# A change to a kernel

A Trainium2 kernel in raw Bass. Each change is traced through the code before it is run; then its result is given, and at the end why.

## The inputs

From the reference program:

~~~python
kernel_name = 'mk_macaron_d1_jaxref_r4_230e6f'
~~~

The reference program's inputs, by name, type and shape:

~~~text
L0_attn_X: float32 [1, 4096, 256]
L0_attn_Wq: float32 [256, 256]
L0_attn_Wk: float32 [256, 256]
L0_attn_Wv: float32 [256, 256]
L0_attn_Wo: float32 [256, 256]
L0_attn_We: float32 [32, 256]
L0_ffn_w_gate: float32 [704, 256]
L0_ffn_w_up: float32 [704, 256]
L0_ffn_w_down: float32 [256, 704]
~~~

## The kernel

This version passes the check below. Parts that the changes do not touch are left out, as marked.

~~~python
from contextlib import ExitStack, contextmanager
import numpy as np
import concourse.bass as bass
from concourse import mybir
F32 = mybir.dt.float32
F32R = mybir.dt.float32r
I32 = mybir.dt.int32
ALU = mybir.AluOpType
ACT = mybir.ActivationFunctionType
AX = mybir.AxisListType
P = 128
T = 4096
TT = T // P
D = 256
KD = D // P
H = 16
DK = D // H
DE = D // 8
I = 704
HI = I // 2
IP = 768
KI = IP // P
BLK = 16
QB = 512
NQB = T // QB
KT = T // P
QT = QB // P
KB = T // 512
STEPS = H * NQB
# ... lines 30 to 34 left out
        self.eng, self.sem, self.base, self.n = eng, sem, 0, 0
# ... lines 36 to 71 left out
        self.src, self.nb, self.xn, self.step = src, nb, xn, step
# ... lines 73 to 77 left out
        chain.step(dve.tensor_reduce(q.amax, blocks_of(q.src), AX.X, ALU.max, apply_absolute_value=True))
# ... lines 79 to 93 left out
    last = []
# ... lines 95 to 98 left out
def quant_back(pool, chain, q, dst, free=None):
# ... lines 100 to 108 left out
def weights_phase(nc, sem, weights, ident, sel, x_all, x_in, stats, out_w, dram, w_saved):
    wg, wu, wd, wq, wk, wv, wo, we = weights
    with ExitStack() as ctx:
        sb = lambda name, shape, dt=F32: ctx.enter_context(nc.sbuf_tensor(name, shape, dt))
# ... lines 113 to 125 left out
        ps = [ctx.enter_context(nc.psum_tensor(f"w_ps{n}", [P, 2, 512], F32)) for n in range(4)]
# ... lines 127 to 244 left out
def ffn_phase(nc, sem, tag, x_all, norm, ident, reload, w, out, w_saved):
    stats, mean, var, tmp, rstd, root = norm
    with ExitStack() as ctx:
        sb = lambda name, shape, dt=F32: ctx.enter_context(nc.sbuf_tensor(name + tag, shape, dt))
# ... lines 249 to 281 left out
        with nc.Block() as block:
# ... lines 283 to 418 left out
            def _(pe):
# ... lines 420 to 436 left out
                def turn_h(t):
# ... lines 438 to 440 left out
                    for k in range(KI):
                        last = pe.transpose(ht_ps[:, k // 3, (k % 3) * P:(k % 3 + 1) * P], hq[:, k * P:(k + 1) * P], ident[:, :])
                    last.then_inc(ht_ready, 1)
                def down(t):
# ... lines 445 to 447 left out
                    for k in range(KI):
                        last = three_products(pe, y_ps[:, 0:D], ht_hi[:, k, :], ht_lo[:, k, :], w["d_hi"][:, k, :], w["d_lo"][:, k, :],
# ... lines 450 to 467 left out
def projection_phase(nc, sem, x_all, norm, ident, w, v_all, scratch):
    stats, mean, var, tmp, rstd, root = norm
    with ExitStack() as ctx:
        sb = lambda name, shape, dt=F32: ctx.enter_context(nc.sbuf_tensor(name, shape, dt))
# ... lines 472 to 474 left out
        xt_ps = ctx.enter_context(nc.psum_tensor("p_xt_ps", [P, KD, QB], F32))
        out_ps = ctx.enter_context(nc.psum_tensor("p_out_ps", [P, 6, 512], F32))
        chain, var_ready, root_ready, rstd_ready = sem("p_chain"), sem("p_var_ready"), sem("p_root_ready"), sem("p_rstd_ready")
        xh_ready, xt_ready, xhi_ready, xlo_ready = sem("p_xh_ready"), sem("p_xt_ready"), sem("p_xhi_ready"), sem("p_xlo_ready")
        out_ready, hi_ready, lo_ready, v_copied = sem("p_out_ready"), sem("p_hi_ready"), sem("p_lo_ready"), sem("p_v_copied")
# ... lines 480 to 487 left out
        with nc.Block() as block:
            @block.sync
            def _(sp):
                def body(b, n):
                    cols = slice(b * QB, (b + 1) * QB) if isinstance(b, int) else bass.ds(b * QB, QB)
                    for slot in range(NS):
                        sp.wait_ge(hi_ready, NS * b + slot + 1)
                        sp.wait_ge(lo_ready, NS * b + slot + 1)
                        hi, lo = s_hi[n][:, slot, :].bitcast(F32), s_lo[n][:, slot, :].bitcast(F32)
                        if slot < 4:
                            name, rows = "qk"[slot // 2], slice(slot % 2 * P, (slot % 2 + 1) * P)
                            sp.dma_start(scratch[name + "_hi"][rows, cols], hi).then_inc(saved[n], 16)
                            sp.dma_start(scratch[name + "_lo"][rows, cols], lo).then_inc(saved[n], 16)
                        else:
                            dst, parts = (scratch["c_key"], (hi, lo, hi)) if slot == 4 else (scratch["c_query"], (hi, hi, lo))
                            for i, part in enumerate(parts):
                                sp.dma_start(dst[i * DE:(i + 1) * DE, cols], part[0:DE, :]).then_inc(saved[n], 16)
# ... lines 505 to 508 left out
            def _(dve):
                link = Chain(dve, chain)
                norm_scales(dve, link, norm, var_ready, root_ready).then_inc(rstd_ready, 1)
                dve.wait_ge(rstd_ready, 1)
                def x_norm(b):
                    if not is_first(b):
                        dve.wait_ge(xt_ready, b)
                    for j in range(QT):
                        t = b * QT + j
                        last = dve.tensor_scalar(xh[:, j, :], x_all[:, t, :], mean[:, bass.ds(t, 1)], rstd[:, bass.ds(t, 1)],
                                                 ALU.subtract, ALU.mult)
                    last.then_inc(xh_ready, 1)
                def x_lo(b, n):
                    dve.wait_ge(xhi_ready, b + 1)
                    dve.tensor_tensor(xt_lo[n][:, :, :], xt_ps[:, :, :], xt_hi[n][:, :, :].bitcast(F32), ALU.subtract).then_inc(xlo_ready, 1)
                def body(b, n):
                    if not isinstance(b, int) or b >= 2:
                        dve.wait_ge(saved[n], 8 * SAVES * (b - n))
                    for i, (bank, scale, slot) in enumerate(SPLITS):
                        if i == NEXT_AFTER - 1 and has_next(b):
                            x_norm(b + 1)
                        if i == NEXT_AFTER and has_next(b):
                            x_lo(b + 1, 1 - n)
                        dve.wait_ge(hi_ready, NS * b + i + 1)
                        dve.scalar_tensor_tensor(out=s_lo[n][:, slot, :], in0=out_ps[:, bank, :], scalar=scale, in1=s_hi[n][:, slot, :].bitcast(F32),
                                                 op0=ALU.mult, op1=ALU.subtract).then_inc(lo_ready, 1)
# ... lines 535 to 538 left out
            def _(act):
                act.wait_ge(var_ready, 1)
                act.activation(root, var, ACT.Sqrt).then_inc(root_ready, 1)
                def x_hi(b, n):
                    act.wait_ge(xt_ready, b + 1)
                    if not isinstance(b, int) or b >= 2:
                        act.wait_ge(out_ready, NP * (b - 1))
                    act.activation(xt_hi[n][:, :, :], xt_ps[:, :, :], ACT.Copy).then_inc(xhi_ready, 1)
                def body(b, n):
                    if not isinstance(b, int) or b >= 2:
                        act.wait_ge(saved[n], 8 * SAVES * (b - n))
                    for i, (bank, scale, slot) in enumerate(SPLITS):
                        if i == NEXT_AFTER and has_next(b):
                            x_hi(b + 1, 1 - n)
                        act.wait_ge(out_ready, NP * b + bank + 1)
                        if slot == 5:
                            act.wait_ge(lo_ready, NS * b + 5)
                        act.activation(s_hi[n][:, slot, :], out_ps[:, bank, :], ACT.Copy, scale=scale).then_inc(hi_ready, 1)
                    for v, bank in enumerate(V_BANKS):
                        act.wait_ge(out_ready, NP * b + len(PROD) + 1 + v)
                        for i in range(2):
                            last = act.activation(v_all[:, :, b * QT + 2 * v + i, :],
                                                  out_ps[:, bank, i * D:(i + 1) * D].rearrange("p (h i) -> p h i", h=H), ACT.Copy)
                        last.then_inc(v_copied, 1)
                x_hi(0, 0)
                in_pairs(act, NQB, body)
            @block.tensor
            def _(pe):
                def turn(b):
# ... lines 568 to 570 left out
                    for k in range(KD):
                        for j in range(QT):
                            last = pe.transpose(xt_ps[:, k, j * P:(j + 1) * P], xh[:, j, k * P:(k + 1) * P], ident[:, :])
                    last.then_inc(xt_ready, 1)
                def body(b, n):
                    pe.wait_ge(xlo_ready, b + 1)
                    for name, col, bank in PROD:
                        if bank == NEXT_AFTER and has_next(b):
                            turn(b + 1)
                        if not is_first(b):
                            pe.wait_ge(lo_ready, NS * (b - 1) + SPLIT_BY[bank])
                            if bank == V_BANKS[1]:
                                pe.wait_ge(v_copied, 2 * b)
                        cols = slice(col, col + P)
                        for k in range(KD):
                            last = three_products(pe, out_ps[:, bank, :], w[name + "_hi"][:, k, cols], w[name + "_lo"][:, k, cols],
                                                  xt_hi[n][:, k, :], xt_lo[n][:, k, :], k == 0, k == KD - 1)
                        last.then_inc(out_ready, 1)
                    for v, bank in enumerate(V_BANKS):
                        if v == 1:
                            pe.wait_ge(lo_ready, NS * b + SPLIT_BY[bank])
                        for i in range(2):
                            tok = slice((2 * v + i) * P, (2 * v + i + 1) * P)
                            for k in range(KD):
                                last = three_products(pe, out_ps[:, bank, i * D:(i + 1) * D], xt_hi[n][:, k, tok], xt_lo[n][:, k, tok],
                                                      w["v_hi"][:, k, :], w["v_lo"][:, k, :], k == 0, k == KD - 1)
# ... lines 597 to 659 stand in the diff
                link = Chain(pool, filled)
                for n in range(2):
# ... lines 662 to 668 stand in the diff
                    link(pool.memset(vh[n][:, :, DK:DK + 1], 1.0))
                def load_v(n, head):
                    pool.tensor_copy(vh[n][:, :, 0:DK], v_all[:, head, :, :]).then_inc(v_ready, 1)
                load_v(0, 0)
                load_v(1, 1)
                with pool.Fori(0, H // 2 - 1) as hp:
                    for n in range(2):
                        pool.wait_ge(pv_done, V_LEAD + NG * NQB * (2 * hp + n + 1))
# ... lines 677 to 714 stand in the diff
                    for j in range(QT):
                        sp.dma_start(scratch["attended"][bass.ds(s // NQB * DK, DK), bass.ds(s % NQB * QB + j * P, P)],
                                     result[n][32 * j:32 * j + DK, :]).then_inc(stored[n], 16)
                    sp.dma_start(scratch["sums"][bass.ds(s // NQB, 1), bass.ds(s % NQB * QB, QB)].rearrange("h (j t) -> (h j) t", j=QT),
                                 result[n][DK:P:32, :]).then_inc(stored[n], 16)
                for n in range(2):
                    sp.sem_inc(stored[n], R_LEAD)
                with sp.Fori(0, H // 2) as hp:
                    for kp in range(2):
# ... lines 724 to 729 stand in the diff
                                    store(s - 1, 1)
# ... lines 731 to 839 stand in the diff
                    act.wait_ge(pv_done, V_LEAD + NG * (s + 1))
                    act.wait_ge(fin_ready, F_LEAD + s)
                    act.activation(ot[:, :], o_ps[:, :], ACT.Copy).then_inc(ot_ready, 1)
                def take_result(s, n, earlier):
                    act.wait_ge(fin_ready, F_LEAD + s + 1)
                    act.wait_ge(stored[n], R_LEAD + STORES * earlier)
                    act.activation(result[n][:, :], o_fin, ACT.Copy).then_inc(result_ready, 1)
# ... lines 847 to 866 stand in the diff
                                with act.If(unless_first):
                                    take_result(s - 1, 1 - half, u + half - 1)
                steps(act, body)
                take_sums(STEPS - 1)
# ... lines 871 to 898 stand in the diff
    with ExitStack() as ctx:
        sb = lambda name, shape, dt=F32: ctx.enter_context(nc.sbuf_tensor(name, shape, dt))
        sums, inv = sb("o_sums", [P, QB]), sb("o_inv", [P, QB])
        at, scale, at_hi, at_lo = [[sb(f"o_{part}{n}", [P, KD, QB], dt) for n in range(2)]
                                   for part, dt in [("at", F32), ("scale", F32), ("at_hi", F32R), ("at_lo", F32R)]]
        y_ps = [ctx.enter_context(nc.psum_tensor(f"o_y_ps{n}", [P, QT, D], F32)) for n in range(2)]
        reload, sums_loaded, inv_ready, inv_saved = sem("o_reload"), sem("o_sums_loaded"), sem("o_inv_ready"), sem("o_inv_saved")
        loaded, at_ready, ahi_ready, alo_ready = [sem(f"o_loaded{n}") for n in range(2)], sem("o_at_ready"), sem("o_ahi_ready"), sem("o_alo_ready")
        y_ready, x_done, stats_done = sem("o_y_ready"), sem("o_x_done"), sem("o_stats_done")
        LOADS = 16 * KD * 2
        tiled = lambda rows: rows.rearrange("h (c t) -> (h c) t", t=QB)
        with nc.Block() as block:
            @block.sync
            def _(sp):
                sp.dma_start(sums[:, :], tiled(scratch["sums"])).then_inc(sums_loaded, 16)
                for name in w_dram:
                    sp.dma_start(w[name][:, :, :].bitcast(F32), w_dram[name]).then_inc(reload, 16)
                def load_values(b, n):
                    tok = slice(b * QB, (b + 1) * QB) if isinstance(b, int) else bass.ds(b * QB, QB)
                    for k in range(KD):
                        sp.dma_start(at[n][:, k, :], scratch["attended"][k * P:(k + 1) * P, tok]).then_inc(loaded[n], 16)
                def load_scales(b, n):
                    tok = slice(b * QB, (b + 1) * QB) if isinstance(b, int) else bass.ds(b * QB, QB)
                    heads = P // DK
                    for k in range(KD):
                        src = scratch["inv_sums"][k * heads:(k + 1) * heads, tok].unsqueeze(1).to_broadcast([heads, DK, QB])
                        sp.dma_start(scale[n][:, k, :], src).then_inc(loaded[n], 16)
                def body(b, n):
                    if has_next(b):
                        if not is_first(b):
                            sp.wait_ge(alo_ready, b)
                        load_values(b + 1, 1 - n)
                        load_scales(b + 1, 1 - n)
                load_values(0, 0)
                sp.wait_ge(inv_ready, 1)
                sp.dma_start(tiled(scratch["inv_sums"]), inv[:, :]).then_inc(inv_saved, 16)
                sp.wait_ge(inv_saved, 16)
                load_scales(0, 0)
                in_pairs(sp, NQB, body)
# ... lines 938 to 940 left out
            def _(act):
                def at_top(b, n):
                    act.wait_ge(at_ready, b + 1)
                    if not isinstance(b, int) or b >= 2:
                        act.wait_ge(y_ready, b - 1)
                    act.activation(at_hi[n][:, :, :], at[n][:, :, :], ACT.Copy).then_inc(ahi_ready, 1)
                in_pairs(act, NQB, at_top)
            @block.tensor
            def _(pe):
                pe.wait_ge(reload, 16 * len(w_dram))
                def body(b, n):
                    pe.wait_ge(alo_ready, b + 1)
                    if not isinstance(b, int) or b >= 2:
                        pe.wait_ge(x_done, b - 1)
                    for j in range(QT):
                        tok = slice(j * P, (j + 1) * P)
                        for k in range(KD):
                            last = three_products(pe, y_ps[n][:, j, :], at_hi[n][:, k, tok], at_lo[n][:, k, tok], w["o_hi"][:, k, :], w["o_lo"][:, k, :],
                                                  k == 0, k == KD - 1)
                    last.then_inc(y_ready, 1)
                in_pairs(pe, NQB, body)
            @block.vector
            def _(dve):
                def divide(b, n):
                    dve.wait_ge(loaded[n], LOADS * (b // 2 + 1) if isinstance(b, int) else LOADS // 2 * (b - n) + LOADS)
                    dve.tensor_tensor(at[n][:, :, :], at[n][:, :, :], scale[n][:, :, :], ALU.mult).then_inc(at_ready, 1)
                def split(b, n):
                    dve.wait_ge(ahi_ready, b + 1)
                    dve.tensor_tensor(at_lo[n][:, :, :], at[n][:, :, :], at_hi[n][:, :, :].bitcast(F32), ALU.subtract).then_inc(alo_ready, 1)
                def body(b, n):
                    if has_next(b):
                        divide(b + 1, 1 - n)
                    dve.wait_ge(y_ready, b + 1)
                    xb = x_all[:, b * QT:(b + 1) * QT, :] if isinstance(b, int) else x_all[:, bass.ds(b * QT, QT), :]
                    dve.tensor_tensor(xb, y_ps[n][:, :, :], xb, ALU.add).then_inc(x_done, 1)
                    if has_next(b):
                        split(b + 1, 1 - n)
                    dve.wait_ge(x_done, b + 1)
                    for j in range(QT):
                        dve.bn_stats(stats[:, b * QT + j, :], x_all[:, b * QT + j, :]).then_inc(stats_done, 1)
# ... lines 981 to 984 left out
                in_pairs(dve, NQB, body)
                dve.wait_ge(stats_done, TT)
def macaron_kernel(nc, x, wq, wk, wv, wo, we, w_gate, w_up, w_down, out):
    with ExitStack() as ctx:
        sem = lambda name: ctx.enter_context(nc.semaphore(name))
        def sbufs(stack, shapes):
            return {name: stack.enter_context(nc.sbuf_tensor(name, shape, dt)) for name, (shape, dt) in shapes.items()}
        FFN_W = {"gu_hi": ([P, KD, 2 * I], F32R), "gu_lo": ([P, KD, 2 * I], F32R), "d_hi": ([P, KI, D], F32R), "d_lo": ([P, KI, D], F32R)}
        OUT_W = {"o_hi": ([P, KD, D], F32R), "o_lo": ([P, KD, D], F32R)}
        ATTN_W = {f"{n}_{part}": ([P, KD, P if n == "e" else D], F32R) for n in "qkve" for part in ("hi", "lo")}
        dram = {name: nc.dram_tensor("saved_" + name, shape, F32, kind="Internal").ap() for name, (shape, dt) in {**FFN_W, **OUT_W}.items()}
        scratch = {name: nc.dram_tensor("scratch_" + name, [rows, T], F32, kind="Internal").ap()
                   for name, rows in [("q_hi", D), ("q_lo", D), ("k_hi", D), ("k_lo", D), ("c_key", 3 * DE), ("c_query", 3 * DE),
                                      ("attended", D), ("sums", H), ("inv_sums", H)]}
        keep = sbufs(ctx, {"x_all": ([P, TT, D], F32), "ident": ([P, P], F32), "sel": ([P, 32], F32), "stats": ([P, TT, 6], F32),
                           "mean": ([P, TT], F32), "var": ([P, TT], F32), "tmp": ([P, TT], F32), "rstd": ([P, TT], F32), "root": ([P, TT], F32)})
        x_all, ident, sel = keep["x_all"], keep["ident"], keep["sel"]
        norm = (keep["stats"], *(keep[n][:, :] for n in ("mean", "var", "tmp", "rstd", "root")))
        w_saved, ffn_reload = sem("w_saved"), sem("ffn_reload")
        with ExitStack() as values:
            v_all = values.enter_context(nc.sbuf_tensor("v_all", [P, H, TT, DK], F32))
            with ExitStack() as attn_w:
                w = sbufs(attn_w, ATTN_W)
                with ExitStack() as ffn_w:
                    wf, wo_split = sbufs(ffn_w, FFN_W), sbufs(ffn_w, OUT_W)
                    weights_phase(nc, sem, (w_gate, w_up, w_down, wq, wk, wv, wo, we), ident, sel, x_all, x, keep["stats"],
# ... lines 1011 to 1017 stand in the diff
            output_phase(nc, sem, x_all, norm, {n: dram[n] for n in OUT_W}, {n: wo_2[n + "_2"] for n in OUT_W}, scratch,
                         {n: dram[n] for n in FFN_W}, {n: wf_2[n + "_2"] for n in FFN_W}, ffn_reload)
            ffn_phase(nc, sem, "_2", x_all, norm, ident, (ffn_reload, 16 * len(FFN_W)), {n: wf_2[n + "_2"] for n in FFN_W}, out, None)
INS = ["L0_attn_X", "L0_attn_Wq", "L0_attn_Wk", "L0_attn_Wv", "L0_attn_Wo", "L0_attn_We", "L0_ffn_w_gate", "L0_ffn_w_up", "L0_ffn_w_down"]
def kernel(**inputs):
    import concourse.bacc as bacc
    from concourse.bass_utils import run_bass_kernel_spmd
    nc = bacc.Bacc("TRN2", target_bir_lowering=False, num_devices=1)
    arrays, args = {}, []
    for name in INS:
        a = np.ascontiguousarray(inputs[name])
        arrays[f"in_{name}"] = a
        args.append(nc.dram_tensor(f"in_{name}", a.shape, mybir.dt.from_np(a.dtype), kind="ExternalInput").ap())
    args.append(nc.dram_tensor("out_x", (1, T, D), F32, kind="ExternalOutput").ap())
    macaron_kernel(nc, *args)
    return run_bass_kernel_spmd(nc, [arrays], core_ids=[0]).results[0]["out_x"]
~~~

## The check

Each version is built for the chip and then run in the instruction-level simulator with its race detector on. The run must end, and the outputs must be finite and agree with the reference within bounds. A version can fail by a data race, a semaphore race, a deadlock, NaN or inf, wrong values, a read of memory that it has not written, or a refusal by the build. The simulator fills memory that was never written with NaN and refuses most reads of bytes that still belong to an earlier tile. The race detector takes semaphore waits and drains, with what follows from them, as order. Queue order serves between TensorE's matmuls and transposes, except in the row-tile case below; on another engine it does not order a compute instruction's write after an earlier compute instruction's read, whatever the distance. It also counts as data races, when nothing orders them, two engines on one PSUM bank and 32-partition quadrant, reads included; two matmuls from different row tiles of one tiling mode into one bank and quadrant; and two Pool instructions in which different Q7 cores both read or both write the same 16 partitions, the cores being counted from each operand's start partition. A wait on an engine's compute instruction covers its earlier compute instructions. Most reads of SBUF or PSUM bytes last written under another tensor's name are refused, padding included.

## Change 1, to the kernel above

~~~diff
--- before.py
+++ after.py
@@ -597,63 +597,62 @@
                         last.then_inc(out_ready, 1)
                 turn(0)
                 in_pairs(pe, NQB, body)
-FINE = 4
-COARSE = 2
-RING = 8
-GROUP = 4
-NG = KT // GROUP
-TURN_AT = 28
-FINISH_AT = 10
-RESULT_AT = 13
-def attention_phase(nc, sem, sel, ident, v_all, scratch):
+COARSE = 3
+RING = 4
+GROUP = 2
+PAIRS = KT // 2
+NG = PAIRS // GROUP
+UNITS = QT * KB
+AHEAD = 8
+FINISH_AFTER = 15
+SUMS_AFTER = 1
+RESULT_AFTER = 2
+HALF = P // 2
+M_ROW = 2 * DK
+def attention_phase(nc, sem, sel, v_all, scratch):
     with ExitStack() as ctx:
         sb = lambda name, shape, dt=F32: ctx.enter_context(nc.sbuf_tensor(name, shape, dt))
-        key_a, key_b = [sb(f"key_a{n}", [P, T], F32R) for n in range(2)], [sb(f"key_b{n}", [P, T], F32R) for n in range(2)]
-        query_a, query_b = [sb(f"query_a{n}", [P, QB], F32R) for n in range(2)], [sb(f"query_b{n}", [P, QB], F32R) for n in range(2)]
+        key_a, key_b = [sb(f"key_a{n}", [P, T // 2], F32R) for n in range(2)], [sb(f"key_b{n}", [P, T // 2], F32R) for n in range(2)]
+        key_c = sb("key_c", [P, T // 2], F32R)
+        query_a, query_b, query_c = [[sb(f"query_{part}{n}", [P, QB], F32R) for n in range(2)] for part in "abc"]
         max_query = [sb(f"max_query{n}", [P, QB], F32R) for n in range(2)]
         vh = [sb(f"vh{n}", [P, KT, 32]) for n in range(2)]
-        probs = sb("probs", [P, RING, QB])
+        probs = sb("probs", [P, RING, 2, QB])
         ot = sb("ot", [P, QB])
-        tops = sb("tops", [P, QT, KB])
-        neg_max = sb("neg_max", [P, QT])
-        max_hi = sb("max_hi", [P, QT], F32R)
-        max_parts = sb("max_parts", [P, QT, 2])
+        tops = [sb(f"tops{n}", [P, QT, KB]) for n in range(2)]
+        neg_max = [sb(f"neg_max{n}", [P, QT], F32R) for n in range(2)]
         result = [sb(f"result{n}", [P, P]) for n in range(2)]
-        fine = [ctx.enter_context(nc.psum_tensor(f"fine{n}", [P, QB], F32)) for n in range(FINE)]
+        fine = [ctx.enter_context(nc.psum_tensor(f"fine{n}", [P, 2, QB], F32)) for n in range(2)]
         coarse = [ctx.enter_context(nc.psum_tensor(f"coarse{n}", [P, 512], F32)) for n in range(COARSE)]
         o_ps = ctx.enter_context(nc.psum_tensor("o_ps", [P, QB], F32))
-        misc = ctx.enter_context(nc.psum_tensor("misc", [P, 512], F32))
-        first_banks = coarse + fine
-        o_fin = misc[:, 0:P]
-        m_ps = coarse[0][0:2, :]
-        M_ROWS = slice(32, 34)
+        o_fin = coarse[(FINISH_AFTER + 1) % COARSE][:, 0:P]
+        half_rows = lambda r, first, count: slice(r * HALF + first, r * HALF + first + count)
         filled, v_filled = sem("filled"), sem("v_filled")
-        c_loaded = [sem(f"c_loaded{n}") for n in range(2)]
+        c_loaded = sem("c_loaded")
         k_loaded, kb_loaded = [[sem(f"{name}_loaded{n}") for n in range(2)] for name in ("k", "kb")]
         q_loaded = [sem(f"q_loaded{n}") for n in range(2)]
-        mq_loaded = [sem(f"mq_loaded{n}") for n in range(2)]
+        mq_loaded, m_loaded = [[sem(f"{name}_loaded{n}") for n in range(2)] for name in ("mq", "m")]
         v_ready = sem("v_ready")
         fine_ready, probs_ready, pv_done = sem("fine_ready"), sem("probs_ready"), sem("pv_done")
-        coarse_ready, tops_ready, neg_ready, hi_ready, parts_ready, m_turned, m_ready = (
-            sem("coarse_ready"), sem("tops_ready"), sem("neg_ready"), sem("hi_ready"), sem("parts_ready"), sem("m_turned"), sem("m_ready"))
+        coarse_ready, tops_ready, neg_ready = sem("coarse_ready"), sem("tops_ready"), sem("neg_ready")
         ot_ready, fin_ready, result_ready = sem("ot_ready"), sem("fin_ready"), sem("result_ready")
         stored = [sem(f"stored{n}") for n in range(2)]
-        P_LEAD, V_LEAD, F_LEAD, N_LEAD, O_LEAD = FINE, RING // GROUP, 1, 1, 1
+        P_LEAD, V_LEAD, F_LEAD, N_LEAD, O_LEAD = 2, RING // GROUP, 1, 1, 1
         STORES = 16 * (QT + 1)
         R_LEAD = 2 * STORES
-        K_DMAS, KB_DMAS, Q_DMAS, MQ_DMAS = 32, 16, 64, 48
+        C_DMAS, K_DMAS, KB_DMAS, Q_DMAS, MQ_DMAS, M_DMAS = 16 * 6, 16 * 4, 16 * 2, 16 * 10, 16 * 6, 16 * 2 * QT
         def steps(eng, body):
             pairs = NQB // 2
             with eng.Fori(0, H // 2) as hp:
                 for kp in range(2):
                     u = (hp * 2 + kp) * pairs
-                    body(hp, u, 0, kp, last_keys=1 - kp, unless_first=hp if kp == 0 else None, next_head=False)
-                    body(hp, u, 1, kp, last_keys=kp, unless_first=None, next_head=False)
+                    body(hp, u, 0, kp, last_keys=1 - kp, unless_first=hp if kp == 0 else None, ends=NQB)
+                    body(hp, u, 1, kp, last_keys=kp, unless_first=None, ends=NQB - 1)
                     with eng.Fori(1, pairs - 1) as i:
-                        body(hp, u + i, 0, kp, last_keys=kp, unless_first=None, next_head=False)
-                        body(hp, u + i, 1, kp, last_keys=kp, unless_first=None, next_head=False)
-                    body(hp, u + pairs - 1, 0, kp, last_keys=kp, unless_first=None, next_head=False)
-                    body(hp, u + pairs - 1, 1, kp, last_keys=kp, unless_first=None, next_head=True)
+                        body(hp, u + i, 0, kp, last_keys=kp, unless_first=None, ends=NQB - 2)
+                        body(hp, u + i, 1, kp, last_keys=kp, unless_first=None, ends=NQB - 2)
+                    body(hp, u + pairs - 1, 0, kp, last_keys=kp, unless_first=None, ends=2)
+                    body(hp, u + pairs - 1, 1, kp, last_keys=kp, unless_first=None, ends=1)
         with nc.Block() as block:
             @block.gpsimd
             def _(pool):
@@ -662,7 +661,8 @@
                     link(pool.memset(query_b[n][:, :].bitcast(F32), 0.0))
                 for n in range(2):
                     link(pool.memset(key_b[n][:, :].bitcast(F32), 0.0))
-                    link(pool.memset(key_b[n][M_ROWS, :].bitcast(F32), 1.0))
+                    for r in range(2):
+                        link(pool.memset(key_b[n][half_rows(r, M_ROW, 1), :].bitcast(F32), 1.0))
                 link = Chain(pool, v_filled)
                 for n in range(2):
                     link(pool.memset(vh[n][:, :, :], 0.0))
@@ -677,38 +677,58 @@
                         load_v(n, 2 * hp + n + 2)
             @block.sync
             def _(sp):
+                def every_other(rows, r):
+                    return rows.rearrange("d (b two c) -> two d b c", two=2, c=P)[r]
+                def in_blocks(rows):
+                    return rows.bitcast(F32).rearrange("d (b c) -> d b c", c=P)
                 def load_keys_b(n, head):
-                    sp.dma_start(key_b[n][0:DK, :].bitcast(F32), scratch["k_hi"][bass.ds(head * DK, DK), :]).then_inc(kb_loaded[n], 16)
+                    for r in range(2):
+                        src = scratch["k_hi"][bass.ds(head * DK, DK), :]
+                        sp.dma_start(in_blocks(key_b[n][half_rows(r, 0, DK), :]), every_other(src, r)).then_inc(kb_loaded[n], 16)
                 def load_keys_a(n, head):
-                    rows = bass.ds(head * DK, DK)
-                    sp.dma_start(key_a[n][0:DK, :].bitcast(F32), scratch["k_hi"][rows, :]).then_inc(k_loaded[n], 16)
-                    sp.dma_start(key_a[n][DK:2 * DK, :].bitcast(F32), scratch["k_lo"][rows, :]).then_inc(k_loaded[n], 16)
+                    for r in range(2):
+                        for i, name in enumerate(("k_hi", "k_lo")):
+                            src = scratch[name][bass.ds(head * DK, DK), :]
+                            sp.dma_start(in_blocks(key_a[n][half_rows(r, i * DK, DK), :]), every_other(src, r)).then_inc(k_loaded[n], 16)
                 def where(s):
                     if isinstance(s, int):
                         return slice(s // NQB * DK, (s // NQB + 1) * DK), slice(s % NQB * QB, (s % NQB + 1) * QB)
                     return bass.ds((s // NQB) % H * DK, DK), bass.ds(s % NQB * QB, QB)
                 def load_operand_a(n, buffers, s, loaded):
                     rows, cols = where(s)
-                    sp.dma_start(buffers[n][0:DK, :].bitcast(F32), scratch["q_hi"][rows, cols]).then_inc(loaded[n], 16)
-                    sp.dma_start(buffers[n][DK:2 * DK, :].bitcast(F32), scratch["q_hi"][rows, cols]).then_inc(loaded[n], 16)
-                    sp.dma_start(buffers[n][2 * DK:P, :].bitcast(F32), scratch["c_query"][:, cols]).then_inc(loaded[n], 16)
-                def load_queries_b(n, s):
+                    for r in range(2):
+                        for i in range(2):
+                            sp.dma_start(buffers[n][half_rows(r, i * DK, DK), :].bitcast(F32), scratch["q_hi"][rows, cols]).then_inc(loaded[n], 16)
+                        sp.dma_start(buffers[n][half_rows(r, DE, DE), :].bitcast(F32), scratch["c_query"][0:DE, cols]).then_inc(loaded[n], 16)
+                def load_queries(n, s):
+                    load_operand_a(n, query_a, s, q_loaded)
                     rows, cols = where(s)
-                    sp.dma_start(query_b[n][0:DK, :].bitcast(F32), scratch["q_lo"][rows, cols]).then_inc(q_loaded[n], 16)
+                    for r in range(2):
+                        sp.dma_start(query_c[n][half_rows(r, 0, HALF), :].bitcast(F32), scratch["c_query"][DE:DE + HALF, cols]).then_inc(q_loaded[n], 16)
+                        sp.dma_start(query_b[n][half_rows(r, 0, DK), :].bitcast(F32), scratch["q_lo"][rows, cols]).then_inc(q_loaded[n], 16)
+                def load_max(s, n):
+                    sp.wait_ge(neg_ready, s + 1)
+                    with nc.allow_non_contiguous_dma(reason="the maxima lie one to a partition"):
+                        for r in range(2):
+                            for j in range(QT):
+                                sp.dma_start(query_b[n][half_rows(r, M_ROW, 1), j * P:(j + 1) * P].bitcast(F32),
+                                             neg_max[n][:, j:j + 1].bitcast(F32)).then_inc(m_loaded[n], 16)
                 load_keys_a(0, 0)
                 load_operand_a(0, max_query, 0, mq_loaded)
-                for n in range(2):
-                    sp.dma_start(key_a[n][2 * DK:P, :].bitcast(F32), scratch["c_key"]).then_inc(c_loaded[n], 16)
-                load_operand_a(0, query_a, 0, q_loaded)
+                for r in range(2):
+                    for n in range(2):
+                        sp.dma_start(in_blocks(key_a[n][half_rows(r, DE, DE), :]), every_other(scratch["c_key"][0:DE, :], r)).then_inc(c_loaded, 16)
+                    sp.dma_start(in_blocks(key_c[half_rows(r, 0, HALF), :]), every_other(scratch["c_key"][DE:DE + HALF, :], r)).then_inc(c_loaded, 16)
                 load_operand_a(1, max_query, 1, mq_loaded)
-                load_operand_a(1, query_a, 1, q_loaded)
+                sp.wait_ge(filled, 2)
+                load_queries(0, 0)
                 load_keys_a(1, 1)
                 for n in range(2):
-                    sp.wait_ge(filled, 2 * n + 4)
+                    sp.wait_ge(filled, 3 * n + 5)
                     load_keys_b(n, n)
-                    load_queries_b(n, n)
-                sp.wait_ge(coarse_ready, QT * KB)
+                sp.wait_ge(coarse_ready, UNITS // 2)
                 load_operand_a(0, max_query, 2, mq_loaded)
+                load_max(0, 0)
                 def store(s, n):
                     sp.wait_ge(result_ready, N_LEAD + s + 1)
                     s = (s + STEPS) % STEPS
@@ -724,6 +744,8 @@
                         with sp.Fori(0, NQB // 2) as i:
                             for half in range(2):
                                 s = sp.snap((hp * 2 + kp) * NQB + 2 * i + half)
+                                sp.wait_ge(probs_ready, P_LEAD + PAIRS * s)
+                                load_queries(1 - half, s + 1)
                                 if half == 1:
                                     store(s - 1, 0)
                                 elif kp == 1:
@@ -731,109 +753,103 @@
                                 else:
                                     with sp.If(hp + i):
                                         store(s - 1, 1)
-                                sp.wait_ge(fine_ready, KT * (s + 1))
-                                load_operand_a(half, query_a, s + 2, q_loaded)
-                                load_queries_b(half, s + 2)
+                                sp.wait_ge(coarse_ready, UNITS // 2 * (s + 2))
                                 load_operand_a(1 - half, max_query, s + 3, mq_loaded)
+                                load_max(s + 1, 1 - half)
+                        sp.wait_ge(probs_ready, P_LEAD + PAIRS * NQB * (hp * 2 + kp + 1))
                         load_keys_a(kp, (hp * 2 + kp + 2) % H)
                         load_keys_b(kp, (hp * 2 + kp + 2) % H)
                 for n in range(2):
                     sp.wait_ge(k_loaded[n], K_DMAS * (H // 2 + 1))
                     sp.wait_ge(kb_loaded[n], KB_DMAS * (H // 2 + 1))
-                    sp.wait_ge(q_loaded[n], Q_DMAS * (STEPS // 2 + 1))
+                    sp.wait_ge(q_loaded[n], Q_DMAS * (STEPS // 2 + 1 - n))
                     sp.wait_ge(mq_loaded[n], MQ_DMAS * (STEPS // 2 + 2 - n))
+                    sp.wait_ge(m_loaded[n], M_DMAS * (STEPS // 2 + 1 - n))
                 store(STEPS - 1, 1)
                 for n in range(2):
                     sp.wait_ge(stored[n], R_LEAD + STORES * STEPS // 2)
             @block.tensor
             def _(pe):
-                def max_product(bank, n, keys, idx):
-                    q, kb = idx // KB, idx % KB
-                    pe.matmul(bank[:, :], max_query[n][:, q * P:(q + 1) * P], key_a[keys][:, kb * 512:(kb + 1) * 512],
-                              start=True, stop=True).then_inc(coarse_ready, 1)
-                def max_scores(s, n, keys, idx):
+                def max_scores(t, n, keys, idx):
                     if idx == 0:
-                        pe.wait_ge(m_ready, s)
-                    pe.wait_ge(tops_ready, QT * KB * s + idx - COARSE + 1)
-                    max_product(coarse[idx % COARSE], n, keys, idx)
-                def turn_max(s):
-                    pe.wait_ge(parts_ready, s + 1)
-                    for q in range(QT):
-                        last = pe.transpose(m_ps[:, q * P:(q + 1) * P], max_parts[:, q, :], ident[:, :])
-                    last.then_inc(m_turned, 1)
-                def scores_a(s, half, kp, kt):
-                    pe.wait_ge(probs_ready, P_LEAD + KT * s + kt - FINE + 1)
-                    pe.matmul(fine[kt % FINE][:, :], key_a[kp][:, kt * P:(kt + 1) * P], query_a[half][:, :], start=True, stop=False)
-                def scores_b(half, kp, kt):
-                    pe.matmul(fine[kt % FINE][:, :], key_b[kp][:, kt * P:(kt + 1) * P], query_b[half][:, :],
-                              start=False, stop=True).then_inc(fine_ready, 1)
+                        pe.wait_ge(mq_loaded[n], MQ_DMAS * ((t - n) // 2 + 1) if isinstance(t, int) else MQ_DMAS // 2 * (t - n) + MQ_DMAS)
+                    for i in (idx, idx + 1):
+                        if i == FINISH_AFTER + COARSE:
+                            pe.wait_ge(result_ready, t)
+                        elif not isinstance(t, int) or t > 0 or i >= COARSE:
+                            behind = COARSE if i <= FINISH_AFTER or i > FINISH_AFTER + COARSE else COARSE - 1
+                            pe.wait_ge(tops_ready, UNITS * t + i - behind + 1)
+                    for i in (idx, idx + 1):
+                        bank = coarse[(i if i <= FINISH_AFTER else i + 1) % COARSE]
+                        q, r, kb = i // KB, i % 2, i % KB // 2
+                        last = pe.matmul(bank[:, :], max_query[n][half_rows(r, 0, HALF), q * P:(q + 1) * P],
+                                         key_a[keys][half_rows(r, 0, HALF), kb * 512:(kb + 1) * 512], start=True, stop=True)
+                    last.then_inc(coarse_ready, 1)
+                def scores(s, half, kp, i):
+                    cols = slice(i * P, (i + 1) * P)
+                    pe.wait_ge(probs_ready, P_LEAD + PAIRS * s + i - 1)
+                    for r in range(2):
+                        pe.matmul(fine[i % 2][:, r, :], key_a[kp][half_rows(r, 0, HALF), cols], query_a[half][half_rows(r, 0, HALF), :], start=True, stop=False)
+                    for r in range(2):
+                        pe.matmul(fine[i % 2][:, r, :], key_c[half_rows(r, 0, HALF), cols], query_c[half][half_rows(r, 0, HALF), :], start=False, stop=False)
+                    if i == 0:
+                        pe.wait_ge(m_loaded[half], M_DMAS // 2 * (s - half) + M_DMAS)
+                    for r in range(2):
+                        last = pe.matmul(fine[i % 2][:, r, :], key_b[kp][half_rows(r, 0, M_ROW + 1), cols], query_b[half][half_rows(r, 0, M_ROW + 1), :],
+                                         start=False, stop=True)
+                    last.then_inc(fine_ready, 1)
                 def times_v(s, kp, g):
-                    pe.wait_ge(probs_ready, P_LEAD + KT * s + GROUP * (g + 1))
+                    pe.wait_ge(probs_ready, P_LEAD + PAIRS * s + GROUP * (g + 1))
                     if g == 0:
                         pe.wait_ge(ot_ready, O_LEAD + s)
-                    for j in range(GROUP):
-                        kt = GROUP * g + j
-                        last = pe.matmul(o_ps[32 * j:32 * (j + 1), :], vh[kp][:, kt, :], probs[:, kt % RING, :], start=g == 0, stop=g == NG - 1)
+                    for j in range(2 * GROUP):
+                        kt = 2 * GROUP * g + j
+                        last = pe.matmul(o_ps[32 * j:32 * (j + 1), :], vh[kp][:, kt, :], probs[:, kt // 2 % RING, kt % 2, :], start=g == 0, stop=g == NG - 1)
                     last.then_inc(pv_done, 1)
-                def finish(s):
+                def finish(s, free):
                     pe.wait_ge(ot_ready, O_LEAD + s + 1)
-                    pe.wait_ge(result_ready, N_LEAD + s)
+                    pe.wait_ge(tops_ready, free)
                     for j in range(QT):
                         last = pe.matmul(o_fin[32 * j:32 * (j + 1), :], sel[:, :], ot[:, j * P:(j + 1) * P], start=True, stop=True)
                     last.then_inc(fin_ready, 1)
                 pe.sem_inc(pv_done, V_LEAD)
                 pe.sem_inc(fin_ready, F_LEAD)
                 pe.wait_ge(k_loaded[0], K_DMAS)
-                pe.wait_ge(mq_loaded[0], MQ_DMAS)
-                pe.wait_ge(c_loaded[0], 16)
-                for idx in range(QT * KB):
-                    if idx >= len(first_banks):
-                        pe.wait_ge(tops_ready, idx - len(first_banks) + 1)
-                    max_product(first_banks[idx % len(first_banks)], 0, 0, idx)
-                turn_max(0)
-                pe.wait_ge(kb_loaded[0], KB_DMAS)
-                pe.wait_ge(c_loaded[1], 16)
-                def body(hp, u, half, kp, last_keys, unless_first, next_head):
+                pe.wait_ge(c_loaded, C_DMAS)
+                for idx in range(0, UNITS, 2):
+                    max_scores(0, 0, 0, idx)
+                for idx in range(0, AHEAD, 2):
+                    max_scores(1, 1, 0, idx)
+                def body(hp, u, half, kp, last_keys, unless_first, ends):
                     s = pe.snap(2 * u + half)
-                    n_max = 0
-                    def max_next():
-                        nonlocal n_max
-                        if n_max < QT * KB:
-                            max_scores(s + 1, 1 - half, 1 - kp if next_head else kp, n_max)
-                            n_max += 1
+                    def before(work):
+                        if unless_first is None:
+                            work()
+                        else:
+                            with pe.If(unless_first):
+                                work()
                     pe.wait_ge(q_loaded[half], Q_DMAS * (u + 1))
-                    pe.wait_ge(mq_loaded[1 - half], MQ_DMAS * (u + 1 + half))
-                    if next_head:
-                        pe.wait_ge(k_loaded[1 - kp], K_DMAS * (hp + 1 + kp))
-                        pe.wait_ge(kb_loaded[1 - kp], KB_DMAS * (hp + 1 + kp))
-                    else:
-                        pe.wait_ge(v_ready, 2 * hp + kp + 1)
-                    pe.wait_ge(m_ready, s + 1)
-                    for kt in range(KT):
-                        scores_a(s, half, kp, kt)
-                        scores_b(half, kp, kt)
-                        max_next()
-                        if kt == 2:
-                            if unless_first is None:
-                                times_v(s - 1, last_keys, NG - 1)
-                            else:
-                                with pe.If(unless_first):
-                                    times_v(s - 1, last_keys, NG - 1)
-                            max_next()
-                        elif kt % GROUP == 2:
-                            times_v(s, kp, kt // GROUP - 1)
-                            if kt == FINISH_AT:
-                                if unless_first is None:
-                                    finish(s - 1)
-                                else:
-                                    with pe.If(unless_first):
-                                        finish(s - 1)
-                            max_next()
-                        if kt == TURN_AT:
-                            turn_max(s + 1)
+                    pe.wait_ge(v_ready, 2 * hp + kp + 1)
+                    if ends == NQB:
+                        pe.wait_ge(kb_loaded[kp], KB_DMAS * (hp + 1))
+                    for i in range(PAIRS):
+                        scores(s, half, kp, i)
+                        unit = 2 * i + AHEAD
+                        if unit < UNITS:
+                            max_scores(s + 1, 1 - half, 1 - kp if ends == 1 else kp, unit)
+                        else:
+                            if unit == UNITS and ends == 2:
+                                pe.wait_ge(k_loaded[1 - kp], K_DMAS * (hp + 1 + kp))
+                            max_scores(s + 2, half, 1 - kp if ends <= 2 else kp, unit - UNITS)
+                        if i == GROUP - 1:
+                            before(lambda: times_v(s - 1, last_keys, NG - 1))
+                        elif i % GROUP == GROUP - 1:
+                            if unit + 1 == FINISH_AFTER:
+                                before(lambda: finish(s - 1, UNITS * (s + 1) + FINISH_AFTER + 2 - COARSE))
+                            times_v(s, kp, i // GROUP - 1)
                 steps(pe, body)
                 times_v(STEPS - 1, 1, NG - 1)
-                finish(STEPS - 1)
+                finish(STEPS - 1, UNITS * (STEPS + 1) + AHEAD)
             @block.scalar
             def _(act):
                 def take_sums(s):
@@ -847,20 +863,20 @@
                 act.sem_inc(result_ready, N_LEAD)
                 act.sem_inc(probs_ready, P_LEAD)
                 act.sem_inc(ot_ready, O_LEAD)
-                def body(hp, u, half, kp, last_keys, unless_first, next_head):
+                def body(hp, u, half, kp, last_keys, unless_first, ends):
                     s = act.snap(2 * u + half)
-                    for kt in range(KT):
-                        act.wait_ge(fine_ready, KT * s + kt + 1)
-                        if kt % GROUP == 0:
-                            act.wait_ge(pv_done, V_LEAD + NG * s + kt // GROUP - RING // GROUP + 1)
-                        act.activation(probs[:, kt % RING, :], fine[kt % FINE][:, :], ACT.Exp).then_inc(probs_ready, 1)
-                        if kt == 4:
+                    for i in range(PAIRS):
+                        act.wait_ge(fine_ready, PAIRS * s + i + 1)
+                        if i % GROUP == 0:
+                            act.wait_ge(pv_done, V_LEAD + NG * s + (i - RING) // GROUP + 1)
+                        act.activation(probs[:, i % RING, :, :], fine[i % 2][:, :, :], ACT.Exp).then_inc(probs_ready, 1)
+                        if i == SUMS_AFTER:
                             if unless_first is None:
                                 take_sums(s - 1)
                             else:
                                 with act.If(unless_first):
                                     take_sums(s - 1)
-                        if kt == RESULT_AT:
+                        if i == RESULT_AFTER:
                             if unless_first is None:
                                 take_result(s - 1, 1 - half, u + half - 1)
                             else:
@@ -871,28 +887,30 @@
                 take_result(STEPS - 1, 1, STEPS // 2 - 1)
             @block.vector
             def _(dve):
-                def reduce_max(s, idx, banks):
-                    dve.wait_ge(coarse_ready, QT * KB * s + idx + 1)
-                    dve.tensor_reduce(tops[:, idx // KB, idx % KB:idx % KB + 1], banks[idx % len(banks)][:, :], AX.X, ALU.max).then_inc(tops_ready, 1)
-                def max_rows(s, n):
-                    dve.wait_ge(tops_ready, QT * KB * (s + 1))
-                    dve.tensor_reduce(neg_max[:, :], tops[:, :, :], AX.X, ALU.max, negate=True).then_inc(neg_ready, 1)
-                    dve.wait_ge(neg_ready, s + 1)
-                    dve.tensor_copy(max_hi[:, :], neg_max[:, :]).then_inc(hi_ready, 1)
-                    dve.wait_ge(hi_ready, s + 1)
-                    dve.tensor_copy(max_parts[:, :, 0], max_hi[:, :].bitcast(F32))
-                    dve.tensor_tensor(max_parts[:, :, 1], neg_max[:, :], max_hi[:, :].bitcast(F32), ALU.subtract).then_inc(parts_ready, 1)
-                    dve.wait_ge(m_turned, s + 1)
-                    dve.tensor_copy(query_b[n][M_ROWS, :], m_ps).then_inc(m_ready, 1)
-                for idx in range(QT * KB):
-                    reduce_max(0, idx, first_banks)
-                dve.wait_ge(filled, 2)
+                def reduce_max(t, n, idx):
+                    if idx % 2 == 0:
+                        dve.wait_ge(coarse_ready, UNITS // 2 * t + idx // 2 + 1)
+                    bank = coarse[(idx if idx <= FINISH_AFTER else idx + 1) % COARSE]
+                    dve.tensor_reduce(tops[n][:, idx // KB, idx % KB:idx % KB + 1], bank[:, :], AX.X, ALU.max).then_inc(tops_ready, 1)
+                def max_rows(t, n):
+                    dve.wait_ge(tops_ready, UNITS * (t + 1))
+                    if not isinstance(t, int) or t >= 2:
+                        dve.wait_ge(m_loaded[n], M_DMAS // 2 * (t - n))
+                    dve.tensor_reduce(neg_max[n][:, :], tops[n][:, :, :], AX.X, ALU.max, negate=True).then_inc(neg_ready, 1)
+                for idx in range(UNITS):
+                    reduce_max(0, 0, idx)
+                reduce_max(1, 1, 0)
                 max_rows(0, 0)
-                def body(hp, u, half, kp, last_keys, unless_first, next_head):
+                for idx in range(1, AHEAD):
+                    reduce_max(1, 1, idx)
+                def body(hp, u, half, kp, last_keys, unless_first, ends):
                     s = dve.snap(2 * u + half)
-                    for idx in range(QT * KB):
-                        reduce_max(s + 1, idx, coarse)
+                    for idx in range(AHEAD, UNITS):
+                        reduce_max(s + 1, 1 - half, idx)
+                    reduce_max(s + 2, half, 0)
                     max_rows(s + 1, 1 - half)
+                    for idx in range(1, AHEAD):
+                        reduce_max(s + 2, half, idx)
                 steps(dve, body)
 def output_phase(nc, sem, x_all, norm, w_dram, w, scratch, ffn_dram, ffn_w, ffn_reload):
     stats = norm[0]
@@ -1011,7 +1029,7 @@
                                   {**w, **wf, **wo_split}, dram, w_saved)
                     ffn_phase(nc, sem, "_1", x_all, norm, ident, None, wf, None, (w_saved, 16 * len(dram)))
                 projection_phase(nc, sem, x_all, norm, ident, w, v_all, scratch)
-            attention_phase(nc, sem, sel, ident, v_all, scratch)
+            attention_phase(nc, sem, sel, v_all, scratch)
         with ExitStack() as result:
             again = lambda shapes: sbufs(result, {n + "_2": s for n, s in shapes.items()})
             wo_2, wf_2 = again(OUT_W), again(FFN_W)
~~~

### Trace

1. The hunks in order.
- Constants and allocations: `key_a`/`key_b` shrink to [128, 2048] and fold into two 64-row halves. `key_c` and `query_c` are new. `tops` and `neg_max` are doubled, with `neg_max` F32R. `fine` becomes 2 tensors of 2 banks, `coarse` 3 banks, and `o_fin` moves into `coarse[1]`.
- Semaphores: `c_loaded` is single and `m_loaded` is added. `hi_ready`, `parts_ready`, `m_turned` and `m_ready` go.
- Pool: row 32 of each half of `key_b` is set to 1.
- SP: folded loads, `load_max`, new loop waits.
- PE: row-tiled scores and maxima, `times_v`, `finish`.
- ACT: one Exp per pair of key tiles.
- DVE: maxima run 8 units ahead.
- Caller: `ident` is dropped.

2. Space. PSUM is 2×2 + 3 + 1 = 8 banks, exactly full. In SBUF, keys fall from 64 KiB to 40 KiB, `query_c` adds 4 KiB and `probs` stays 16 KiB, so the total shrinks.

3. Layout. With DK=16 and DE=32, each half of `key_a` is k_hi, k_lo, c_key[0:32], and `query_a` is q_hi, q_hi, c_query[0:32]. `key_c` and `query_c` carry c rows 32..95. `key_b` gives k_hi·q_lo in rows 0..15, zero in 16..31 and 1·(-max) in row 32. These are all the earlier products. `every_other` puts key tile 2i+r in half r, columns i·128. `times_v` reads `probs[:, kt // 2 % RING, kt % 2, :]`, the same mapping. The single rounded maximum is common to every key of a query, so it cancels in the quotient.

4. Initialised bytes. `key_a`, `key_c`, `query_a`, `query_c` and `max_query` are filled in all 128 rows by DMA. `key_b` and `query_b` are memset first. `filled` reaches 2 after both `query_b`, then 5 and 8 after each `key_b`. SP waits 2 and `3 * n + 5`, so the loads follow the memsets. The overlapping Pool memsets go through `link`. The Chain body is left out, but the passing code ordered its `M_ROWS` memset by it.

5. DMA counts. c: 2×3 = 6. k: 4. kb: 2. q: 6+4 = 10. mq: 6. m: 2×4 = 8. All match the constants. Final waits: q[0] has 1+64 batches, q[1] 64, mq[0] 2+64, mq[1] 1+64, m[0] 1+64, m[1] 64, each as written. Can two batches overlap on one semaphore? q: `probs_ready >= 2+16s` means step s-1 has consumed its batch. mq: `coarse_ready >= 16(s+2)` means all of t=s+1 ran. m: the s-1 batch was waited on by PE before its Exps. None overlaps.

6. Row tiles in `fine`. Half r always writes bank r, and all three products of a bank start at partition 0 or 64. K=33 and K=64 share a 64-row tile. Different row tiles never meet in one bank. Reuse waits `P_LEAD + 16s + i - 1`, so the Exp of pair i-2 is done. The increment is on the r=1 matmul; the Trainium skill's TensorE page states matmuls finish in program order, so r=0 is covered.

7. Row tiles in `coarse`. Units 0..15 use bank i%3, later ones (i+1)%3, and neighbouring users of a bank can differ in r.
- i=3 takes bank 0 and waits for 1 reduce.
- i=16 takes bank 2, last used by 14, and waits 15.
- i=17 takes bank 0, last used by 15, and waits 16.
- i=18 takes bank 1 after `finish` and waits `result_ready >= t`.
- i=19 takes bank 2 after 16 and waits 17.
- The next t, i=0 takes bank 0 after unit 29 and waits 32t-2, exactly 30 units of t-1.

At t=0, i=18 has a trivial wait, but the earlier wait of 16 covers unit 13. Every reuse is ordered.

8. `o_fin` in `coarse[1]`. `finish(s-1)` is issued at i=3 (unit 14, after 15) and waits tops 32(s+1)+14, so unit 13 is reduced. ACT reads it, and `result_ready` N_LEAD+s = s+1 = t holds unit 18 back. Units 16 and 17 use banks 2 and 0. At s=0 `finish` is skipped and the lead of 1 satisfies t=1. No bank conflict.

9. `times_v` and the ring. NG=8, V_LEAD=2. ACT at i=0 waits 8s+1 and at i=2 waits 8s+2, which is `times_v(s-1,7)` at PE i=1. At i=4 it waits 8s+3, which is `times_v(s,0)` at PE i=3. Slots i%4 are therefore free. Four column quadrants of `o_ps` each get one tile per group, started at g=0 after `ot_ready`.

10. Does PE/ACT lock up around i=1..3? ACT does Exp 1, then `take_sums` waits for the group PE issues at i=1. PE's scores(2) and (3) need only Exps 0 and 1. ACT does Exp 2 and waits `fin_ready`; PE reaches `finish` needing `ot_ready` from `take_sums`. It closes.

11. DVE. tops[half] is written by `reduce_max(s+2, half, 0)` after `max_rows(s)` read it. Queue order is no help here. In body s, DVE waits `coarse_ready` for unit (s+1,10), and PE issued that after `tops_ready >= 32(s+1)+8`. That count is from an instruction after `max_rows(s)`, so the read is covered. `neg_max[n]` is rewritten after `m_loaded` 64(t-n): t=2 needs 128, the first batch. `max_rows` waits 32(t+1) for its own tops.

12. `load_max`. It writes row 32/96 of query_b[1-half] for s+1, after `probs_ready >= 2+16s` freed that buffer. PE waits 64(s-half)+128 before its first `key_b` product. DVE's `max_rows(s+1)` needs unit (s+2,0), issued at PE i=12 of step s; its `max_query` came in SP iteration s-1, or the prelude at s=0. SP's store in iteration s needs only the result made at PE i=3. No cycle.

13. Keys. At s%8==6, i=12 first uses the next head's key and waits 64(hp+1+kp): kp=0 gives hp+1 loads, kp=1 hp+2, right. `kb_loaded` is waited on at the head's first step. Reload follows all Exps of the head, and its maxima ended earlier. The final t=129 uses key 0, loaded nine times; units 0..7 match DVE's reduces. The last `finish` waits 32·129+8, all of them.

14. Legality. The DMA takes [128,1] into [1,128], equal counts under the non-contiguous allowance. `tensor_reduce` max writes F32R in SBUF, a 4-byte type, and is no sum. The Trainium skill does not say whether the builder objects to either. This is the leftover doubt.

15. Weighing. No race, cycle or count fault was found. The riskiest new access is unit 18 reusing `coarse[1]` after `o_fin`, closed by `pe.wait_ge(result_ready, t)`. The forecast is a pass, with builder acceptance of the small maxima DMA the main uncertainty.

Verdict before the run: it passes the check (chance of passing: 80 in 100).

### Result

The version passed the check. It also gave the right result on a Trainium2 chip.

## Why change 1 passed

A near version deadlocked:

~~~text
DeadlockException: Deadlock detected!
simulate(): machine quiescent with 21 timeline(s) still parked — deadlock:
  The program has branches, so an instruction said to be still to come may never run.
  Core 0: PE is stuck at I-8134 (Matmult, kernel.py:813): tops_ready (Sem185) is 4136 and must be >= 4142. Everything found on this core that adds to it has run; DVE I-10696 (TensorReduce, kernel.py:895) is the last in program order.
[cut]
~~~

From that version to this one:

~~~diff
--- before.py
+++ after.py
@@ -807,7 +807,7 @@
                         last = pe.matmul(o_ps[32 * j:32 * (j + 1), :], vh[kp][:, kt, :], probs[:, kt // 2 % RING, kt % 2, :], start=g == 0, stop=g == NG - 1)
                     last.then_inc(pv_done, 1)
-                def finish(s):
+                def finish(s, free):
                     pe.wait_ge(ot_ready, O_LEAD + s + 1)
-                    pe.wait_ge(tops_ready, UNITS * (s + 2) + FINISH_AFTER + 2 - COARSE)
+                    pe.wait_ge(tops_ready, free)
                     for j in range(QT):
                         last = pe.matmul(o_fin[32 * j:32 * (j + 1), :], sel[:, :], ot[:, j * P:(j + 1) * P], start=True, stop=True)
@@ -846,10 +846,9 @@
                         elif i % GROUP == GROUP - 1:
                             if unit + 1 == FINISH_AFTER:
-                                before(lambda: finish(s - 1))
+                                before(lambda: finish(s - 1, UNITS * (s + 1) + FINISH_AFTER + 2 - COARSE))
                             times_v(s, kp, i // GROUP - 1)
                 steps(pe, body)
                 times_v(STEPS - 1, 1, NG - 1)
-                pe.wait_ge(tops_ready, UNITS * (STEPS + 1) + AHEAD)
-                finish(STEPS - 1)
+                finish(STEPS - 1, UNITS * (STEPS + 1) + AHEAD)
             @block.scalar
             def _(act):
~~~

The easiest place to break is the last `finish`, after `steps(pe, body)`. PE writes `o_fin` in `coarse[1]` and must first wait until DVE has reduced that bank's last maxima. In the loop, `finish(s - 1, UNITS * (s + 1) + FINISH_AFTER + 2 - COARSE)` asks for 32(s+1)+14, which DVE reaches because body s reduces units 8..31 of t=s+1, units 0..7 having been reduced before it.

After the loop only AHEAD=8 units of t=129 exist. DVE's total is 32·129+8 = 4136. `finish(STEPS - 1, UNITS * (STEPS + 1) + AHEAD)` waits for exactly that, and unit 7, the last user of `coarse[1]`, is included.

The near version kept the loop formula inside `finish`: with s=127 it gives 32·129+14 = 4142. The message reports PE stuck on `tops_ready` at 4136, needing 4142, with DVE's last TensorReduce already run. The separate wait for 4136 placed before it passed, but could not lower the wait inside.

The deciding rule comes from the code and the message: a wait may not exceed the sum of all increments. In the steady loop both versions wait for the same number, so only the tail differs. The bank reuse is also safe: unit 18 waits `result_ready` >= t, after ACT has read `o_fin`. The simulator run and the chip run both passed.

The trace in hindsight. The forecast was right. Step 13 decided it: it counted units 0..7 of t=129 on both engines and found the last `finish` waiting for 32·129+8, DVE's whole total. Step 8 gave the loop's own wait, 32(s+1)+14, and the reuse of `coarse[1]`. Step 4 leaned on the left-out `Chain` body for the order of the overlapping Pool memsets. The result settles the doubt of step 14: the build accepts both the [128,1] to [1,128] DMA and the F32R output of the max reduce.

To carry over. When maxima or other work is run ahead of the main loop and a helper is called once more after it, recompute the helper's semaphore threshold for the tail and compare it with the producer's final total.
